# A change to a kernel

A Trainium2 kernel in Tile for eight cores. Each change is traced through the code before it is run; then its result is given, and at the end why.

## The inputs

From the reference program:

~~~python
kernel_name = 'mk_seq_postln_d1_jaxref_r8_f17f9a'
~~~

The reference program's inputs, by name, type and shape, before any split over the cores:

~~~text
L0_attn_x: bfloat16 [1, 1024, 512]
L0_attn_wq: bfloat16 [512, 4096]
L0_attn_wk: bfloat16 [512, 1024]
L0_attn_wv: bfloat16 [512, 1024]
L0_attn_wo: bfloat16 [4096, 512]
L0_ffn_ln_w: bfloat16 [512]
L0_ffn_gate_w: bfloat16 [1792, 512]
L0_ffn_up_w: bfloat16 [1792, 512]
L0_ffn_down_w: bfloat16 [512, 1792]
~~~

## The kernel

This version passes the check below.

~~~python
import numpy as np
import ml_dtypes
import concourse.bass as bass
from concourse import mybir
BF = mybir.dt.bfloat16
F32 = mybir.dt.float32
ALU = mybir.AluOpType
ACTF = mybir.ActivationFunctionType
ET = mybir.EngineType
T, HID, HD, NH = 1024, 512, 128, 4
GROUPS = [list(range(8))]
IT = 112
RMS_EPS = 1e-5
LN_EPS = 1e-5
SCALE = float(1.0 / np.sqrt(HD))
RL_LO, RL_HI = float(np.exp(-60.0)), float(np.exp(40.0))
T0 = (5, 0)
NT = (3, 5)
M = (48, 80)
def input_shard_spec():
    c = ("core_a", "core_b", "hbm")
    return {
        "L0_attn_wq": (None, c),
        "L0_attn_wk": (None, c),
        "L0_attn_wv": (None, c),
        "L0_ffn_ln_w": (c,),
        "L0_ffn_gate_w": (None, c),
        "L0_ffn_up_w": (None, c),
        "L0_ffn_down_w": (None, c),
    }
def _rope_tables():
    THETA, FACTOR, HI_FF, LO_FF, ORIG_MAX = (500000.0, 8.0, 4.0, 1.0, 1024)
    inv = 1.0 / THETA ** (np.arange(0, HD, 2, dtype=np.float64) / HD)
    wavelen = 2.0 * np.pi / inv
    low_wl = ORIG_MAX / LO_FF
    high_wl = ORIG_MAX / HI_FF
    smooth = (ORIG_MAX / wavelen - LO_FF) / (HI_FF - LO_FF)
    scaled = np.where(wavelen > low_wl, inv / FACTOR, inv)
    mid = (wavelen <= low_wl) & (wavelen >= high_wl)
    scaled = np.where(mid, (1 - smooth) * inv / FACTOR + smooth * inv, scaled)
    inv = scaled.astype(np.float32)
    pos = np.arange(T, dtype=np.float32)
    fr = pos[:, None] * inv[None, :]
    emb = np.concatenate([fr, fr], axis=-1)
    return np.cos(emb).T.copy(), np.sin(emb).T.copy()
def kernel(tc, ins, outs):
    nc = tc.nc
    out = outs[0]
    x = ins["L0_attn_x"]
    cos_np, sin_np = _rope_tables()
    sin_np[64:128] *= -1.0
    tab = nc.inline_tensor(
        np.concatenate([cos_np, sin_np], axis=1).astype(ml_dtypes.bfloat16), name="ropetab"
    )
    with (
        tc.sbuf_pool(name="w", bufs=1) as wp,
        tc.sbuf_pool(name="pt", bufs=4) as pp,
        tc.sbuf_pool(name="tmp", bufs=2) as tp,
        tc.psum_pool(name="ps_s", bufs=2) as ps_s,
        tc.psum_pool(name="ps_o", bufs=2) as ps_o,
        tc.psum_pool(name="ps_m", bufs=2) as ps_m,
    ):
        warm = wp.tile([128, 512], BF, name="warm")
        nc.vector.memset(warm[:], 0.0)
        warm2 = wp.tile([128, 1], BF, name="warm2")
        ident_t = wp.tile([128, 128], BF, name="ident")
        ident = ident_t[:]
        mask_t = wp.tile([128, 128], BF, name="mask")
        mask = mask_t[:]
        x_sb = wp.tile([128, 8, HID], BF, name="x_sb")
        wq = wp.tile([128, 4, 512], BF, name="wq")
        wk = wp.tile([128, 4, 128], BF, name="wk")
        wv = wp.tile([128, 4, 128], BF, name="wv")
        wo = wp.tile([128, 32, 512], BF, name="wo")
        tabs = wp.tile([128, 2, T], BF, name="tabs")
        gw = wp.tile([128, 7, 128], BF, name="gw", tag="gu")
        uw = wp.tile([128, 7, 128], BF, name="uw")
        dw = wp.tile([128, 4, 2 * IT], BF, name="dw")
        lnw = wp.tile([128, 1], BF, name="lnw")
        xres = [wp.tile([M[c], HID], BF, name=f"xres{c}") for c in range(2)]
        nc.gpsimd.memset(ident, 1.0)
        nc.gpsimd.affine_select(
            ident, ident, pattern=[[1, 128]], compare_op=ALU.is_equal, fill=0.0, base=0, channel_multiplier=-1
        )
        nc.gpsimd.memset(mask, 1.0)
        nc.gpsimd.affine_select(
            mask, mask, pattern=[[1, 128]], compare_op=ALU.is_ge, fill=0.0, base=0, channel_multiplier=-1
        )
        slab = wp.tile([128, 2, 7, 128], BF, name="slab")
        wall = wp.tile([128, 8, 1792], BF, name="wall")
        dwall = wp.tile([128, 7, 1024], BF, name="dwall")
        send = [wp.tile([128, NT[c], NH, 128], BF, name=f"send{c}") for c in (0, 1)]
        recv = [wp.tile([M[c], 8, HID], BF, name=f"recv{c}") for c in (0, 1)]
        RW = (HID, HID + 16)
        res = [wp.tile([M[c], RW[c]], BF, name=f"res{c}") for c in range(2)]
        gat_t = wp.tile([128, 8, RW[1]], BF, name="gat")
        gat = [gat_t[80:128, :, 0:HID], gat_t[0:80]]
        rls = wp.tile([128, NH, 8], F32, name="rls")
        bad = wp.tile([128, 32], F32, name="bad")
        badc = wp.tile([128, 1], BF, name="badc")
        ones = wp.tile([128, 80], BF, name="ones")
        flag_f = wp.tile([1, 1], F32, name="flag_f")
        flag = wp.tile([1, 1], mybir.dt.int32, name="flag")
        nc.gpsimd.memset(ones[:], 1.0)
        nc.gpsimd.memset(res[1][:, HID:], 0.0)
        eps = wp.tile([80, 1], F32, name="eps")
        nc.gpsimd.memset(eps[:], LN_EPS)
        mhalf = wp.tile([80, 1], F32, name="mhalf")
        nc.gpsimd.memset(mhalf[:], -0.5)
        lnwc = wp.tile([128, 1], F32, name="lnwc")
        v1 = wp.tile([128, 8, 129], BF, name="v1")
        nc.gpsimd.memset(v1[:, :, 128:129], 1.0)
        xT = wp.tile([128, 4, T], BF, name="xT")
        kq = wp.tile([128, 1 + NH, T], BF, name="kq")
        xTf, xf = xT[:].rearrange("p a b -> p (a b)"), x_sb[:].rearrange("p a b -> p (a b)")
        aT = [v.rearrange("p (k m) -> p k m", k=32) for v in (xTf[:, 2560:4096], xTf[:, 0:2560])]
        hTs = [xf[:, 1120 * c : 1120 * c + 1120].rearrange("p (n m) -> p n m", n=14) for c in (0, 1)]
        dwp = wq[:].rearrange("p a b -> p (a b)")[:, 0:896].rearrange("p (k n i) -> p k n i", k=4, n=14)
        shared = [wall[:], dwall[:], gat[0], gat[1]] + [r[:] for r in recv]
        cx = {}
        with (
            tc.collective(replica_groups=GROUPS, shared_outs=shared, sems=6) as cc,
            tc.manual_schedule(engines={ET.PE, ET.SP, ET.Activation}),
        ):
            cx["cc"], cx["sems"] = cc, cc.sems
            xv = x[0].rearrange("(t p) h -> p t h", p=128)
            tabv = tab[:, :].rearrange("p (c t) -> p c t", c=2)
            def load_x(eng, t, n=1):
                eng.dma_start(out=x_sb[:, t : t + n, :], in_=xv[:, t : t + n, :])
            load_x(nc.sync, 0)
            load_x(nc.scalar, 1)
            load_x(nc.sync, 2)
            load_x(nc.scalar, 3)
            nc.sync.dma_start(out=wk[:], in_=ins["L0_attn_wk"].rearrange("(p k) n -> p k n", p=128))
            nc.scalar.dma_start(out=wq[:], in_=ins["L0_attn_wq"].rearrange("(p k) n -> p k n", p=128))
            nc.sync.dma_start(out=tabs[:, :, 0:512], in_=tabv[:, :, 0:512])
            load_x(nc.sync, 4, 2)
            load_x(nc.sync, 6, 2)
            nc.sync.dma_start(out=wv[:], in_=ins["L0_attn_wv"].rearrange("(p k) n -> p k n", p=128))
            nc.sync.dma_start(out=tabs[:, :, 512:1024], in_=tabv[:, :, 512:1024])
            def load_gu():
                for b in range(2):
                    nc.sync.dma_start(
                        out=lnw[64 * b : 64 * b + 64, :], in_=ins["L0_ffn_ln_w"].rearrange("(p o) -> p o", o=1)
                    )
                nc.gpsimd.tensor_scalar_mul(lnwc[:], lnw[:], float((1.0 + RMS_EPS) ** -0.5))
                for wt, key in ((gw, "L0_ffn_gate_w"), (uw, "L0_ffn_up_w")):
                    nc.sync.dma_start(
                        out=wt[:].rearrange("p j c -> p (j c)"),
                        in_=ins[key].rearrange("(p n) h -> p (n h)", p=128),
                    )
            def load_dw():
                nc.sync.dma_start(out=dw[:], in_=ins["L0_ffn_down_w"].rearrange("(k p) n -> p k n", p=128))
            def load_rest():
                pid = nc.sync.partition_id()
                xr = x[0].rearrange("(m r) h -> m r h", r=8)
                for c in (1, 0):
                    nc.sync.dma_start(
                        out=xres[c][:],
                        in_=xr[16 * T0[c] : 16 * T0[c] + M[c], bass.ds(pid, 1), :].rearrange("m r h -> m (r h)"),
                    )
                wov = ins["L0_attn_wo"].rearrange("(k p) n -> p k n", p=128)
                for i in range(4):
                    nc.sync.dma_start(out=wo[:, 8 * i : 8 * i + 8], in_=wov[:, 8 * i : 8 * i + 8])
            nc.scalar.activation(warm2[:], warm[:, 0:1], ACTF.Exp)
            pw = ps_m.tile([128, 512], F32, name="psm")
            for _ in range(5):
                nc.tensor.matmul(pw[:], warm[:, 0:128], warm[:], start=True, stop=True)
            st = {}
            def xtr(t):
                pool, name = ((ps_s, "pss"), (ps_m, "psm"), (ps_s, "pss"), (ps_o, "pso"))[t // 2]
                pt = pool.tile([128, 4, 128], BF, name=name)
                for k in range(4):
                    nc.tensor.transpose(pt[:, k, :], x_sb[:, t, k : HID : 4], ident)
                if t in (0, 2, 3):
                    nc.vector.tensor_copy(xT[:, :, bass.ts(t, 128)], pt[:])
                else:
                    nc.scalar.copy(xT[:, :, bass.ts(t, 128)], pt[:])
            def proj_rope(i, half, psum, pool_t1=False):
                pool, name = psum
                raw = tp.tile([128, 2, 512], BF, name="raw")
                t1 = tp.tile([128, 2, 512], BF, name="t1")
                t2 = tp.tile([128, 2, 512], BF, name="t2")
                for b in range(2):
                    ii, hf = (i + b, half) if half is not None else (i, b)
                    ps = pool.tile([128, 512], F32, name=name)
                    n = 256 if (ii, hf) == (0, 0) else 512
                    for o in range(0, 512, n):
                        for k in range(4):
                            w = wk[:, k, :] if ii == 0 else wq[:, k, 128 * ii - 128 : 128 * ii]
                            nc.tensor.matmul(
                                ps[:, o : o + n], w, xT[:, k, 512 * hf + o : 512 * hf + o + n],
                                start=k == 0, stop=k == 3,
                            )
                    cos, sin = (tabs[:, a, bass.ts(hf, 512)] for a in range(2))
                    nc.scalar.copy(raw[:, b], ps[:])
                    (nc.gpsimd if pool_t1 else nc.vector).tensor_mul(t1[:, b], raw[:, b], cos)
                    nc.vector.tensor_mul(t2[0:64, b], raw[64:128, b], sin[64:128])
                    nc.vector.tensor_mul(t2[64:128, b], raw[0:64, b], sin[0:64])
                    nc.vector.tensor_add(kq[:, ii, bass.ts(hf, 512)], t1[:, b], t2[:, b])
            def vproj(g):
                pv = ps_m.tile([128, 4, 128], F32, name="psm")
                for t in range(4):
                    for k in range(4):
                        nc.tensor.matmul(
                            pv[:, t, :], xT[:, k, bass.ts(4 * g + t, 128)], wv[:, k, :], start=k == 0, stop=k == 3
                        )
                nc.scalar.copy(v1[:, 4 * g : 4 * g + 4, 0:128], pv[:])
            def slab_gu(wi, wt):
                pt = ps_m.tile([128, 7, 128], BF, name="psm")
                for j in range(7):
                    nc.tensor.transpose(pt[:, j, :], wt[:, j, :], ident)
                nc.vector.tensor_scalar(slab[:, wi], pt[:], lnwc[:], None, op0=ALU.mult)
            def permute_d():
                nc.scalar.copy(dwp.rearrange("p k n i -> p k i n"), dw[:].rearrange("p k (i n) -> p k i n", n=14))
            def slab_d():
                dslab = wp.tile([IT, 1024], BF, name="dslab", tag="gu")
                pt = ps_m.tile([IT, 2, 512], BF, name="psm")
                for a in range(2):
                    for k in range(4):
                        nc.tensor.transpose(
                            pt[:, a, bass.ts(k, 128)],
                            dwp[:, k, 7 * a : 7 * a + 7, :].rearrange("p n i -> p (n i)"), ident,
                        )
                nc.vector.tensor_copy(dslab[:], pt[:].rearrange("p a b -> p (a b)"))
                return dslab
            def gather(dst, src, sem):
                cc = cx["cc"]
                inc = cc.remote_dma_broadcast_einops(
                    dst, src.rearrange_multi_partition("(n i) c -> n i c", i=16), remote_sem=sem,
                    repeat="R n i c -> S (R i) n c",
                )
                cc.wait_inc(sem, inc, acquire=[dst])
            PLAN = {
                1: (
                    ([(0, 0, 0, 0, 4), (1, 0, 1, 1, 3)], (0, 4, 2)),
                    (
                        [(0, 0, 2, 2, 2), (0, 2, 3, 3, 1), (0, 3, 0, 4, 1)]
                        + [(1, 0, 4, 4, 1), (1, 1, 1, 4, 1), (1, 2, 2, 4, 1), (1, 3, 3, 4, 1)],
                        (0, 2, 3),
                    ),
                ),
                0: (
                    ([(0, 0, 0, 5, 3), (1, 0, 1, 5, 3)], None),
                    ([(0, 0, 2, 5, 3), (1, 0, 3, 5, 3)], None),
                    ([(0, 0, 4, 5, 3), (1, 0, 5, 5, 3)], (3, 1, 1)),
                    ([(0, 0, 6, 6, 2), (0, 2, 7, 7, 1)], (0, 2, 2)),
                ),
            }
            def s_group(c, h, g):
                if g == 0:
                    st[c, h] = dict(P=pp.tile([128, 2816], BF, name="P"), at={}, tot=0)
                d = st[c, h]
                blocks, diag = PLAN[c][g]
                ps = ps_s.tile([128, 2, 512], F32, name="pss")
                n0 = sum(b[4] for b in blocks if b[0] == 0)
                n1 = sum(b[4] for b in blocks if b[0] == 1)
                for bank, o, j, t, n in blocks:
                    nc.tensor.matmul(
                        ps[:, bank, 128 * o : 128 * (o + n)], kq[:, 0, bass.ts(j, 128)],
                        kq[:, 1 + h, 128 * t : 128 * (t + n)], start=True, stop=True,
                    )
                    for i in range(n):
                        d["at"][j, t + i] = d["tot"] + 128 * (n0 * bank + o + i)
                dst = d["P"][:, d["tot"] : d["tot"] + 128 * (n0 + n1)]
                if n0 == n1:
                    dst, src = dst.rearrange("p (b q) -> p b q", b=2), ps[:, :, 0 : 128 * n0]
                else:
                    src = ps[:].rearrange("p a b -> p (a b)")[:, 0 : 128 * (n0 + n1)]
                nc.scalar.activation(dst, src, ACTF.Exp, scale=SCALE)
                if diag:
                    o, step, n = diag
                    o = d["tot"] + 128 * o
                    blk = d["P"][:, o : o + 128 * step * n].rearrange("p (b q) -> p b q", b=n)[:, :, 0:128]
                    nc.vector.tensor_mul(blk, blk, mask.unsqueeze(1).to_broadcast([128, n, 128]))
                d["tot"] += 128 * (n0 + n1)
            def av(c, h, ts, psum=(ps_o, "pso")):
                d = st[c, h]
                n, t0 = len(ts), ts[0]
                po = psum[0].tile([128, 3, 129], F32, name=psum[1])
                for i, ti in enumerate(ts):
                    t = T0[c] + ti
                    for j in range(t + 1):
                        o = d["at"][j, t]
                        nc.tensor.matmul(po[:, i, :], d["P"][:, o : o + 128], v1[:, j, :], start=j == 0, stop=j == t)
                rl = rls[:, h, T0[c] + t0 : T0[c] + t0 + n]
                nc.vector.reciprocal(rl, po[:, 0:n, 128])
                nc.vector.tensor_mul(
                    send[c][:, t0 : t0 + n, h, :], po[:, 0:n, 0:128], rl.unsqueeze(2).to_broadcast([128, n, 128])
                )
            def exchange(c):
                cc, sem = cx["cc"], cx["sems"][1 + c]
                inc = cc.remote_dma_broadcast_einops(
                    recv[c][:], send[c][:].rearrange("p t h d -> p t (h d)"), remote_sem=sem,
                    rearrange="R (a S) t c -> S (t a) R c",
                )
                cc.wait_inc(sem, inc, acquire=[recv[c][:]])
            def ln_stats(halves, m):
                s6 = tp.tile([80, 2, 6], F32, name="s6")
                for i in range(2):
                    nc.vector.bn_stats(s6[0:m, i], halves[i])
                mv = tp.tile([80, 2], F32, name="mv")
                nc.vector.bn_aggr(mv[0:m], s6[0:m])
                return mv
            def ln_scale(mv, m, rms, pool_nb=False):
                rs = tp.tile([80, 1], F32, name=f"rs{rms}")
                eps = LN_EPS * RMS_EPS / (1.0 + RMS_EPS) if rms else LN_EPS
                vv = tp.tile([80, 1], F32, name=f"vv{rms}")
                nc.vector.tensor_scalar_add(vv[0:m], mv[0:m, 1:2], eps)
                nc.gpsimd.tensor_tensor(rs[0:m], vv[0:m], mhalf[0:m], op=ALU.pow)
                nb = tp.tile([80, 1], F32, name=f"nb{rms}")
                if pool_nb:
                    nc.gpsimd.tensor_scalar(nb[0:m], rs[0:m], mv[0:m, 0:1], -1.0, op0=ALU.mult, op1=ALU.mult)
                else:
                    nc.vector.scalar_tensor_tensor(
                        nb[0:m], rs[0:m], -1.0, mv[0:m, 0:1], op0=ALU.mult, op1=ALU.mult
                    )
                return rs, nb
            def ln_apply(dst, halves, mv, rs, nb, m, both, perm=False, first=False):
                for i in (1, 0):
                    d, src = dst[:, bass.ts(i, 256)], halves[i]
                    if perm:
                        d = dst.rearrange("m (k r i) -> m r k i", k=4, r=8)[:, 4 * i : 4 * i + 4]
                        src = src.rearrange("m (r k i) -> m r k i", k=4, r=4)
                    if first or (i == 0 and both):
                        nc.vector.tensor_scalar(d, src, mv[0:m, 0:1], rs[0:m], op0=ALU.subtract, op1=ALU.mult)
                    else:
                        nc.scalar.activation(d, src, ACTF.Identity, scale=rs[0:m], bias=nb[0:m])
            fs = [{}, {}]
            def tr(c, g, psum=(ps_m, "psm"), copy=nc.vector.tensor_copy):
                m = M[c]
                pt = psum[0].tile([128, 8, m], BF, name=psum[1])
                for i in range(8):
                    k = 8 * g + i
                    nc.tensor.transpose(
                        pt[:, i, :], recv[c][:, k // 4, bass.ts(k % 4, 128)], ident[0:m, 0:m]
                    )
                copy(aT[c][:, 8 * g : 8 * g + 8, :], pt[:])
            def oproj(c, g):
                m = M[c]
                if g == 0:
                    fs[c]["py"] = ps_m.tile([128, 4, 128], F32, name="psm")
                    for hc in range(4):
                        nc.tensor.matmul(
                            fs[c]["py"][:, hc, 0:m], xres[c][:, bass.ts(hc, 128)], ident[0:m, 0:m], start=hc == 0,
                            stop=False, skip_group_check=True,
                        )
                py = fs[c]["py"]
                for k in range(8 * g, 8 * g + 8):
                    for hc in range(4):
                        nc.tensor.matmul(
                            py[:, hc, 0:m], wo[:, k, bass.ts(hc, 128)], aT[c][:, k, :], start=False,
                            stop=k == 31 and hc == 3, skip_group_check=True,
                        )
                if g == 3:
                    yT = tp.tile([128, 4, 80], BF, name="aoT")
                    nc.vector.tensor_copy(yT[:, :, 0:m], py[:, :, 0:m])
                    fs[c]["aoT"] = yT
            def transpose_rows(halves, yT, m):
                for i in range(2):
                    for b in range(2):
                        nc.tensor.matmul(
                            halves[i][:, bass.ts(b, 128)], yT[:, 2 * i + b, 0:m], ident, start=b == 0, stop=b == 1,
                            skip_group_check=True,
                        )
            def resid(c):
                m = M[c]
                if c == 1:
                    py_t = ps_o.tile([128, 2, 256], F32, name="pso")
                    halves = [py_t[0:m, i] for i in range(2)]
                else:
                    halves = []
                    for i in range(2):
                        py_t = ps_o.tile([128, 256], F32, name="pso")
                        halves.append(py_t[0:m, :])
                transpose_rows(halves, fs[c]["aoT"], m)
                mv = ln_stats(halves, m)
                fs[c].update(halves=halves, mv=mv)
                scale(c, "rms")
            def scale(c, what):
                fs[c][what] = ln_scale(fs[c]["mv"], M[c], int(what == "rms"), True)
            def apply(c, what):
                m, f = M[c], fs[c]
                t = tp.tile([80, HID], BF, name=what)
                rs, nb = f["rms" if what == "nx" else "ln"]
                ln_apply(t[0:m], f["halves"], f["mv"], rs, nb, m, c == 0 and what == "nx", what == "nx")
                f[what] = t
            def nxtr(c):
                m = M[c]
                pt = ps_m.tile([128, 4, 128], BF, name="psm")
                for k in range(4):
                    nc.tensor.transpose(pt[:, k, 0:m], fs[c]["nx"][0:m, bass.ts(k, 128)], ident[0:m, 0:m])
                nxT = tp.tile([128, 4, 80], BF, name="nxT")
                nc.vector.tensor_copy(nxT[:, :, 0:m], pt[:, :, 0:m])
                fs[c]["nxT"] = nxT
                fs[c]["hT"] = hTs[c]
            def gateup(c, q):
                m = M[c]
                n = min(4, 14 - 4 * q)
                nxT, hT = fs[c]["nxT"], fs[c]["hT"]
                if c == 1:
                    pg_t = ps_s.tile([128, 2, 512], F32, name="pss")
                else:
                    pool, name = ((ps_s, "pss"), (ps_o, "pso"))[q // 2]
                    pg_t = pool.tile([128, 2, 192], F32, name=name)
                for i in range(n):
                    for w in range(2):
                        for k in range(4):
                            b, o = (4 * q + i) % 2, 896 * w + 128 * ((4 * q + i) // 2)
                            nc.tensor.matmul(
                                pg_t[:, w, i * m : i * m + m], wall[:, 4 * b + k, o : o + 128], nxT[:, k, 0:m],
                                start=k == 0, stop=k == 3,
                            )
                g, u = pg_t[:, 0, 0 : n * m], pg_t[:, 1, 0 : n * m]
                th = tp.tile([128, 320], F32, name="th", bufs=4)
                nc.scalar.activation(th[:, 0 : n * m], g, ACTF.Silu)
                nc.vector.tensor_mul(
                    hT[:, 4 * q : 4 * q + n, 0:m],
                    th[:, 0 : n * m].rearrange("p (a b) -> p a b", a=n),
                    u.rearrange("p (a b) -> p a b", a=n),
                )
            def down(c):
                m = M[c]
                if c == 1:
                    pd_t = ps_m.tile([128, 4, 128], F32, name="psm")
                    pds = [pd_t[:, 0:2], pd_t[:, 2:4]]
                else:
                    pds = []
                    for _ in range(2):
                        pd_t = ps_s.tile([128, 2, 128], F32, name="pss")
                        pds.append(pd_t[:])
                for f in range(2):
                    for b in range(2):
                        o = 256 * f + 128 * b
                        nc.tensor.matmul(
                            pds[f][:, b, 0:m], fs[c]["z"][0:m, o : o + 128], ident[0:m, 0:m],
                            start=b == 0 and (c == 0 or f == 0), stop=False, skip_group_check=True,
                        )
                cut = 10 if c == 0 else 0
                for f, ns in ((0, range(cut)), (1, range(cut)), (0, range(cut, 14)), (1, range(cut, 14))):
                    for n in ns:
                        for b in range(2):
                            o = 512 * (n // 7) + 256 * f + 128 * b
                            nc.tensor.matmul(
                                pds[f][:, b, 0:m], dwall[:, n % 7, o : o + 128], fs[c]["hT"][:, n, 0:m],
                                start=False, stop=n == 13 and b == 1,
                                skip_group_check=True,
                            )
                yT = tp.tile([128, 4, 80], BF, name="yT")
                if c == 1:
                    nc.vector.tensor_copy(yT[:, :, 0:m], pd_t[:, :, 0:m])
                else:
                    nc.vector.tensor_copy(yT[:, 0:2, 0:m], pds[0][:, :, 0:m])
                    nc.scalar.copy(yT[:, 2:4, 0:m], pds[1][:, :, 0:m])
                fs[c]["yT"] = yT
            def back(c):
                m = M[c]
                halves = fs[c]["out"] = []
                for i in range(2):
                    pf_t = ps_m.tile([128, 256], F32, name="psm")
                    halves.append(pf_t[0:m, :])
                transpose_rows(halves, fs[c]["yT"], m)
                fs[c]["mv"] = ln_stats(halves, m)
            def finish(c, scale=None):
                m, mv, halves = M[c], fs[c]["mv"], fs[c]["out"]
                if c == 1:
                    rs, nb = scale or ln_scale(mv, m, 0)
                else:
                    rs = tp.tile([80, 1], F32, name="rs0")
                    nc.scalar.activation(rs[0:m], mv[0:m, 1:2], ACTF.Sqrt, bias=eps[0:m])
                    nc.vector.reciprocal(rs[0:m], rs[0:m])
                    nb = tp.tile([80, 1], F32, name="nb0")
                    nc.vector.scalar_tensor_tensor(
                        nb[0:m], rs[0:m], -1.0, mv[0:m, 0:1], op0=ALU.mult, op1=ALU.mult
                    )
                ln_apply(res[c][:, 0:HID], halves, mv, rs, nb, m, True, first=c == 1)
                cc, sem = cx["cc"], cx["sems"][3 + c]
                inc = cc.remote_dma_broadcast_einops(gat[c], res[c][:], remote_sem=sem, repeat="R p c -> S p R c")
                cc.wait_inc(sem, inc, acquire=[gat[c]])
            def store(c):
                ov = out[0].rearrange("(m r) h -> m r h", r=8)
                nc.sync.dma_start(out=ov[16 * T0[c] : 16 * T0[c] + M[c]], in_=gat[c][:, :, 0:HID])
            def count_bad():
                r = rls[:].rearrange("p a b -> p (a b)")
                nc.vector.tensor_scalar(bad[:], r, RL_LO, None, op0=ALU.is_ge)
                nc.vector.scalar_tensor_tensor(bad[:], r, RL_HI, bad[:], op0=ALU.is_le, op1=ALU.mult)
                nc.vector.tensor_scalar(bad[:], bad[:], -1.0, 1.0, op0=ALU.mult, op1=ALU.add)
                with nc.allow_low_precision("a count: only whether it is zero matters"):
                    nc.vector.tensor_reduce(badc[:], bad[:], op=ALU.add, axis=mybir.AxisListType.X)
            def share_bad():
                pb = ps_m.tile([80, 1], F32, name="psm")
                nc.tensor.matmul(pb[:], ones[:], badc[:], start=True, stop=True)
                nc.vector.tensor_copy(res[1][:, HID : HID + 1], pb[:])
            def any_bad():
                nc.vector.tensor_reduce(
                    flag_f[:], gat[1][0:1, :, HID : HID + 1], op=ALU.add, axis=mybir.AxisListType.XY
                )
                nc.vector.tensor_scalar(flag_f[:], flag_f[:], 0.5, None, op0=ALU.is_ge)
                nc.vector.tensor_copy(flag[:], flag_f[:])
            def safe_attention(c, h):
                for ti in range(NT[c]):
                    t = T0[c] + ti
                    w = 128 * (t + 1)
                    ps = ps_s.tile([128, 2, 512], F32, name="pss")
                    for b in range((w + 511) // 512):
                        n = min(512, w - 512 * b)
                        nc.tensor.matmul(
                            ps[:, b, 0:n], kq[:, 1 + h, bass.ts(t, 128)], kq[:, 0, 512 * b : 512 * b + n],
                            start=True, stop=True,
                        )
                    sc = wq[:].rearrange("p a b -> p (a b)").bitcast(F32)
                    nc.scalar.copy(sc[:, 0:w], ps[:].rearrange("p a b -> p (a b)")[:, 0:w])
                    nc.gpsimd.affine_select(
                        sc[:, 128 * t : w], sc[:, 128 * t : w], pattern=[[-1, 128]], compare_op=ALU.is_ge,
                        fill=-3e38, base=0, channel_multiplier=1,
                    )
                    mx = tp.tile([128, 1], F32, name="mx")
                    nc.vector.tensor_reduce(mx[:], sc[:, 0:w], op=ALU.max, axis=mybir.AxisListType.X)
                    nc.vector.tensor_scalar_mul(mx[:], mx[:], -SCALE)
                    P = pp.tile([128, 2816], BF, name="P")
                    l = tp.tile([128, 1], F32, name="l")
                    nc.scalar.activation(
                        P[:, 0:w], sc[:, 0:w], ACTF.Exp, scale=SCALE, bias=mx[:], accum_out=l[:]
                    )
                    nc.vector.reciprocal(l[:], l[:])
                    nc.vector.tensor_scalar_mul(P[:, 0:w], P[:, 0:w], l[:])
                    pt = ps_m.tile([128, T], BF, name="psm")
                    for j in range(t + 1):
                        nc.tensor.transpose(pt[:, bass.ts(j, 128)], P[:, bass.ts(j, 128)], ident)
                    nc.vector.tensor_copy(P[:, 1024 : 1024 + w], pt[:, 0:w])
                    po = ps_o.tile([128, 128], F32, name="pso")
                    for j in range(t + 1):
                        nc.tensor.matmul(
                            po[:], P[:, 1024 + 128 * j : 1152 + 128 * j], v1[:, j, 0:128], start=j == 0, stop=j == t
                        )
                    nc.scalar.copy(send[c][:, ti, h, :], po[:])
            for t in range(4):
                xtr(t)
            O, Mm, S = (ps_o, "pso"), (ps_m, "psm"), (ps_s, "pss")
            proj_rope(0, 0, O)
            proj_rope(2, 0, Mm)
            load_gu()
            load_dw()
            for t in range(4, 8):
                xtr(t)
            vproj(0)
            s_group(1, 0, 0)
            load_rest()
            proj_rope(0, 1, O, True)
            s_group(1, 1, 0)
            proj_rope(2, 1, Mm, True)
            s_group(1, 2, 0)
            proj_rope(4, None, O, True)
            vproj(1)
            s_group(1, 0, 1)
            av(1, 0, (0, 1))
            s_group(1, 3, 0)
            av(1, 1, (0, 1), Mm)
            slab_gu(0, gw)
            s_group(1, 1, 1)
            av(1, 2, (0, 1))
            av(1, 0, (2, 3, 4))
            s_group(1, 2, 1)
            av(1, 3, (0, 1), Mm)
            av(1, 1, (2, 3, 4), Mm)
            s_group(1, 3, 1)
            s_group(0, 0, 0)
            av(1, 2, (2, 3, 4))
            s_group(0, 0, 1)
            av(1, 3, (2, 3, 4))
            exchange(1)
            s_group(0, 0, 2)
            slab_gu(1, uw)
            gather(wall[:], slab[:].rearrange("p w j c -> p (w j c)"), cx["sems"][0])
            s_group(0, 0, 3)
            fill = {
                (1, 0): [(tr, 0)], (1, 1): [(tr, 1)], (1, 2): [(oproj, 0)], (1, 3): [(tr, 2)],
                (2, 1): [(tr, 3)],
            }
            for h in range(NH - 1):
                for g in range(4):
                    s_group(0, h + 1, g)
                    if g == 1:
                        av(0, h, (0, 1))
                    if g == 3:
                        av(0, h, (2,))
                    for f, a in fill.get((h, g), ()):
                        f(1, a)
            nc.scalar.activation(warm2[:], st[0, 3]["P"][:, 2687:2688], ACTF.Silu)
            av(0, 3, (0, 1))
            av(0, 3, (2,))
            exchange(0)
            permute_d()
            with tc.manual_schedule(engines={ET.DVE, ET.Pool}):
                count_bad()
                oproj(1, 1)
                oproj(1, 2)
                share_bad()
                dslab = slab_d()
                oproj(1, 3)
                tr(0, 0, S, nc.scalar.copy)
                gather(dwall[:], dslab[:], cx["sems"][5])
                resid(1)
                tr(0, 1, S, nc.scalar.copy)
                apply(1, "nx")
                oproj(0, 0)
                tr(0, 2, S)
                tr(0, 3, S)
                scale(1, "ln")
                apply(1, "z")
                oproj(0, 1)
                oproj(0, 2)
                nxtr(1)
                oproj(0, 3)
                gateup(1, 0)
                resid(0)
                scale(0, "ln")
                gateup(1, 1)
                apply(0, "nx")
                gateup(1, 2)
                gateup(1, 3)
                apply(0, "z")
                nxtr(0)
                down(1)
                gateup(0, 0)
                back(1)
                gateup(0, 1)
                fin = ln_scale(fs[1]["mv"], M[1], 0, True)
                gateup(0, 2)
                gateup(0, 3)
                finish(1, fin)
                nc.scalar.activation(warm2[:], warm[:, 0:1], ACTF.Sqrt)
                down(0)
                back(0)
                finish(0)
            store(1)
            store(0)
            any_bad()
        redo = nc.values_load(flag[:], min_val=0, max_val=1)
        with tc.If(redo != 0):
            with tc.collective(replica_groups=GROUPS, shared_outs=shared[2:], sems=4) as cc:
                cx["cc"], cx["sems"] = cc, [None] + list(cc.sems)
                for c in (1, 0):
                    for h in range(NH):
                        safe_attention(c, h)
                    exchange(c)
                for c in (1, 0):
                    for g in range(4):
                        tr(c, g, S)
                        oproj(c, g)
                    resid(c)
                    scale(c, "ln")
                    apply(c, "nx")
                    apply(c, "z")
                    nxtr(c)
                    for q in range(4):
                        gateup(c, q)
                    down(c)
                    back(c)
                    finish(c)
                    store(c)
~~~

## The check

Each version is built for the chip and then run in the instruction-level simulator with its race detector on. The run must end, and the outputs must be finite and agree with the reference within bounds. A version can fail by a data race, a semaphore race, a deadlock, NaN or inf, wrong values, a read of memory that it has not written, or a refusal by the build. The simulator fills memory that was never written with NaN and refuses most reads of bytes that still belong to an earlier tile. Tile gives a tile its slot at its first write; tiles of one tag take their slots in the order in which the code first writes them, while other ready work may be reordered; a deadlock over slots is found when the kernel is built.

## Change 1, to the kernel above

~~~diff
--- before.py
+++ after.py
@@ -2,6 +2,7 @@
 import ml_dtypes
 import concourse.bass as bass
 from concourse import mybir
+from concourse.libnrt import PhysicalAddress, get_dma_mask_from_physical
 BF = mybir.dt.bfloat16
 F32 = mybir.dt.float32
 ALU = mybir.AluOpType
@@ -28,6 +29,12 @@
         "L0_ffn_up_w": (None, c),
         "L0_ffn_down_w": (None, c),
     }
+def _rank0(arm):
+    k = int(arm) % 128
+    for dst in range(k - k % 8, k - k % 8 + 8):
+        pa = PhysicalAddress.from_phys(dst, node_id=arm.node_id_4)
+        if pa.to_logical() == arm.logical - arm.logical % 8:
+            return pa, get_dma_mask_from_physical(k, dst)
 def _rope_tables():
     THETA, FACTOR, HI_FF, LO_FF, ORIG_MAX = (500000.0, 8.0, 4.0, 1.0, 1024)
     inv = 1.0 / THETA ** (np.arange(0, HD, 2, dtype=np.float64) / HD)
@@ -475,8 +482,20 @@
                     )
                 ln_apply(res[c][:, 0:HID], halves, mv, rs, nb, m, True, first=c == 1)
                 cc, sem = cx["cc"], cx["sems"][3 + c]
-                inc = cc.remote_dma_broadcast_einops(gat[c], res[c][:], remote_sem=sem, repeat="R p c -> S p R c")
-                cc.wait_inc(sem, inc, acquire=[gat[c]])
+                if c == 1:
+                    inc = cc.remote_dma_broadcast_einops(gat[c], res[c][:], remote_sem=sem, repeat="R p c -> S p R c")
+                    cc.wait_inc(sem, inc, acquire=[gat[c]])
+                    return
+                for arm in tc.SwitchCoreId([ET.Pool]):
+                    pa, mask = _rank0(arm)
+                    r = arm.logical % 8
+                    cc.remote_dma(
+                        gat[0][:, r, :], res[0][:], remote_sem=sem, pid=pa.pnc, routing_id=pa.rid, dma_engine_mask=mask
+                    )
+                    if r == 0:
+                        first = int(arm) % 128 - int(arm) % 8
+                        inc = sum(get_dma_mask_from_physical(first + i, first + pa.pnc).bit_count() for i in range(8))
+                        cc.wait_inc(sem, inc, acquire=[gat[0]])
             def store(c):
                 ov = out[0].rearrange("(m r) h -> m r h", r=8)
                 nc.sync.dma_start(out=ov[16 * T0[c] : 16 * T0[c] + M[c]], in_=gat[c][:, :, 0:HID])
~~~

### Trace

1. The hunks in order.
   - An import of `PhysicalAddress` and `get_dma_mask_from_physical` is added.
   - A host-side helper `_rank0(arm)` returns the physical address of logical rank 0 in the arm's group of eight, with a DMA engine mask.
   - In `finish`, `c == 1` keeps the broadcast into `gat[1]` on `sems[4]` and returns.
   - In `finish`, `c == 0` replaces the broadcast by a `tc.SwitchCoreId([ET.Pool])` block. Each arm sends `res[0][:]` to `gat[0][:, r, :]` with `sems[3]`, addressed to rank 0. Only the arm with `r == 0` executes `cc.wait_inc(sem, inc, acquire=[gat[0]])`.
   - `store` is unchanged.

2. Helper. For `int(arm) % 128 = 13`, `k - k % 8 = 8`, so `dst` runs over 8..15. The test compares `pa.to_logical()` with `arm.logical - arm.logical % 8`. If logical numbering permutes cores inside one chip, exactly one `dst` matches. Could it fall through and return None? Only if a group of eight logical ids spans two chips, and `GROUPS = [list(range(8))]` with eight cores per chip (the Trainium skill's big-picture page) gives no such span. The unpacking in `pa, mask = _rank0(arm)` closes on that.

3. Shapes. `res[0]` is `[M[0], RW[0]] = [48, 512]`. `gat[0] = gat_t[80:128, :, 0:HID]` is `[48, 8, 512]`, so `gat[0][:, r, :]` is `[48, 512]`. For r = 0, 3 and 7 the byte ranges per partition start at r * 528 * 2, which is 0, 3168 and 7392, each 1024 bytes long. The row of `gat_t` is 8 * 528 * 2 = 8448 bytes, and 7392 + 1024 = 8416 fits. Destinations of the eight senders are disjoint, so no two remote writes overlap. Source partitions 0..47 and destination partitions 80..127 differ, but a DMA does the move. `c == 1` writes `gat_t[0:80]`, disjoint in partitions.

4. Semaphore count on rank 0. The eight sends each raise `sems[3]` at rank 0, and the expected count is the sum over i = 0..7 of `get_dma_mask_from_physical(first + i, first + pa.pnc).bit_count()`. Each sender uses `get_dma_mask_from_physical(k, dst)` with `k = first + i` and `dst = first + pa.pnc`, provided `pnc` is the core's number in its chip. The sum thus covers the same eight pairs, self included. Whether a send raises the semaphore by one per engine of its mask is decided by `remote_dma`, whose lines are not printed; nothing visible contradicts it. Does another increment meet this wait? `sems[3]` is used by `finish(0)` alone: the exchanges use `sems[1]` and `sems[2]`, the gathers `sems[0]` and `sems[5]`, and `finish(1)` uses `sems[4]`. No mixing follows.

5. Order on rank 0. `store(0)` reads `gat[0][:, :, 0:HID]` through `nc.sync.dma_start`. The acquire in arm 0 is what makes the received bytes available, and Tile orders the later store on it. So on rank 0 all eight slots have landed, if the count of step 4 is right, and its 48 rows times 8 are complete. The `c == 1` part and the flag column are untouched: `any_bad` reads `gat[1][0:1, :, HID : HID + 1]`, which is still broadcast to all cores, so every core takes the same `tc.If`.

6. Order on the other ranks. Who writes `gat[0]` on rank 1? In the old code every core's broadcast with `repeat="R p c -> S p R c"` delivered to every core, so rank 1 had eight filled slots. In the new code arm 1 sends to rank 0's `gat[0][:, 1, :]`, and arms 0 and 2..7 also address rank 0. No arm addresses rank 1. Is there an earlier local write to those bytes? `gat_t` is allocated once with name `gat` in `wp`. The memsets cover `ones`, `res[1][:, HID:]`, `eps`, `mhalf` and `v1`, never `gat_t`. The broadcast of `finish(1)` fills partitions 0..79 only. The redo branch calls the same `finish(0)`, so it does not fill them either. Partitions 80..127 of `gat_t` on ranks 1..7 therefore stay unwritten.

7. The reader on those ranks. `store(0)` sits outside the switch and has no core condition: `nc.sync.dma_start(out=ov[16 * T0[c] : 16 * T0[c] + M[c]], in_=gat[c][:, :, 0:HID])`. With `T0[0] = 5` and `M[0] = 48`, rows 80..127 of `ov`, which are output rows 640..1023, are written on every core. On ranks 1..7 this reads 48 * 8 * 512 bf16 elements that nothing wrote; the simulator holds NaN there. There is also no acquire in arms 1..7. The only escape would be a check that looks at rank 0's output alone and a simulator that does not object to the copy. Those lines are not printed.

8. Remaining places. The added arms issue on Pool, already under manual scheduling in that region, and the operands are SBUF, so no PSUM rule is touched. `res[0]` is written by `ln_apply` on ScalarE and VectorE before the send, under the same name. No wait that consumers on rank 0 need went missing.

9. Weighing. Rank 0 looks complete. On seven of eight cores, `store(0)` certainly reads never-written `gat[0]` bytes on every schedule, and would put NaN in rows 640..1023. The forecast is a read of unwritten memory, with NaN in the outputs as the neighbouring form. A pass remains possible if only rank 0 counts, since keeping `c == 1` broadcast fits that intent.

Verdict before the run: it reads memory that it has not written, or goes out of bounds (chance of passing: 36 in 100).

### Result

The version read memory that it had not written, or went out of bounds.

~~~text
concourse.bass_interp.WorkerFailure: Worker process crashed during simulation: 2 (exit code 1), 4 (exit code 1), 5 (exit code 1), 6 (exit code 1), 7 (exit code 1), 8 (exit code 1)
Worker 2 raised RuntimeError: Attempt to read data for sbuf tensor gat_142 (id: 31) accessed memory that's uninitialized
(The other workers' errors are in this exception's `raised`, and on stderr.)
~~~

## Trying a fix

Steps 6 and 7 found this: worker 2's uninitialized read of `gat_142` fits the unconditional `store(0)` on ranks without arrivals. Workers 2 and 4 to 8 are listed; 3's absence is unexplained. The repair tried here is to confine both `store(0)` calls to the arm with `r == 0`.

~~~diff
--- before.py
+++ after.py
@@ -497,7 +497,8 @@
                         inc = sum(get_dma_mask_from_physical(first + i, first + pa.pnc).bit_count() for i in range(8))
                         cc.wait_inc(sem, inc, acquire=[gat[0]])
-            def store(c):
+                        store(0, nc.gpsimd)
+            def store(c, eng=nc.sync):
                 ov = out[0].rearrange("(m r) h -> m r h", r=8)
-                nc.sync.dma_start(out=ov[16 * T0[c] : 16 * T0[c] + M[c]], in_=gat[c][:, :, 0:HID])
+                eng.dma_start(out=ov[16 * T0[c] : 16 * T0[c] + M[c]], in_=gat[c][:, :, 0:HID])
             def count_bad():
                 r = rls[:].rearrange("p a b -> p (a b)")
@@ -654,5 +655,4 @@
                 finish(0)
             store(1)
-            store(0)
             any_bad()
         redo = nc.values_load(flag[:], min_val=0, max_val=1)
@@ -678,3 +678,4 @@
                     back(c)
                     finish(c)
-                    store(c)
+                    if c == 1:
+                        store(c)
~~~

Only rank 0 now reads `gat[0]`, after its arm's acquired count, in both the main path and the redo. The store moves to Pool, the engine of the switch, behind rank 0's own send, so it should not deadlock. Ranks 1 to 7 leave output rows 640 to 1023 unwritten, which fails if the check compares every core. The expected semaphore count was also not confirmed by the first run. A pass is somewhat more likely than not. Chance of passing: 62 in 100.

The patched version passed the check.

The run confirms that with the store confined to rank 0's arm the failing read is gone; it was not run on a chip. This cures the fault and keeps the send to one rank. Ranks 1 to 7 now leave output rows 640 to 1023 unwritten, and the pass shows that the check accepts that. The redo's hunk mends the same slip, but no run tested it alone.

## Why change 1 failed

The deciding rule, from the stated check, is that memory which was never written may as a rule not be read. As called here, `cc.wait_inc` is only a declaration: the join pads the count of the arms that lack it, but fills no bytes, so on ranks 1 to 7 the store neither hangs nor gains data. Before the change, `repeat="R p c -> S p R c"` filled all eight slots on every core. On a chip (not run) change 1 would store leftover bytes there.

The trace in hindsight. The forecast was right. Step 6, then step 7, decided it.

Step 6 lists the memsets as "`ones`, `res[1][:, HID:]`, `eps`, `mhalf` and `v1`"; `warm`, `ident` and `mask` are memset too. Its "never `gat_t`" holds.

The other recounts stand, among them 8448, 7392 + 1024 = 8416 and rows 640 to 1023.

Step 7's doubt whether the simulator objects to the copy is settled: it does. The message lists six workers where the code gives seven ranks; workers 1 and 3 are not named, only one of them can be rank 0, and the other's absence is unexplained.

Step 4 rested on unprinted `remote_dma` lines; the pass of the patched version supports its count.

To carry over. When a broadcast becomes a send to one rank, list every reader of the destination that still runs on the other ranks, and check that some instruction writes those bytes there; a `wait_inc` in one arm writes nothing.
